# A change to a kernel

A Trainium2 kernel in raw Bass. Each change is traced through the code before it is run; then its result is given, and at the end why.

## The inputs

From the reference program:

~~~python
kernel_name = 'mk_macaron_d2_jaxref_r8_a78b52'
~~~

The reference program's inputs, by name, type and shape:

~~~text
L0_attn_x: float32 [16, 256, 128]
L0_attn_qkv_w: float32 [384, 128]
L0_attn_qkv_b: float32 [384]
L0_attn_out_w: float32 [128, 128]
L0_attn_out_b: float32 [128]
L0_ffn_wqkv: float32 [2, 128, 1536]
L0_ffn_q_scale: float32 [2, 64]
L0_ffn_k_scale: float32 [2, 64]
L0_ffn_wo: float32 [2, 512, 128]
L0_ffn_ln_g: float32 [2, 128]
L0_ffn_ln_b: float32 [2, 128]
L0_ffn_w1: float32 [2, 128, 682]
L0_ffn_b1: float32 [2, 682]
L0_ffn_w2: float32 [2, 341, 128]
L0_ffn_b2: float32 [2, 128]
L1_attn_qkv_weight: float32 [384, 128]
L1_attn_proj_weight: float32 [128, 128]
L1_attn_proj_bias: float32 [128]
L1_ffn_wr: float32 [128, 8]
L1_ffn_br: float32 [8]
L1_ffn_w1: float32 [8, 128, 512]
L1_ffn_b1: float32 [8, 512]
L1_ffn_w2: float32 [8, 512, 128]
L1_ffn_b2: float32 [8, 128]
~~~

## The kernel

This version passes the check below. Parts that the changes do not touch are left out, as marked.

~~~python
from contextlib import ExitStack
import numpy as np
import concourse.bass as bass
from concourse import mybir
F32 = mybir.dt.float32
I32 = mybir.dt.int32
F32R = mybir.dt.float32r
BF16 = mybir.dt.bfloat16
ALU = mybir.AluOpType
ACT = mybir.ActivationFunctionType
AX = mybir.AxisListType.X
SEQS, T, D = 16, 256, 128
LANES = 2
TILES = T // 128
P = 128
HEADS, DH, WIN = 8, 64, 64
INNER = HEADS * DH
HID = int(D * 4 * 2 / 3)
# ... lines 19 to 27 left out
NE, EF = 8, 512
EC = EF // P
TT = SEQS * TILES
BACK = 4
ROWS = TT + NE - 1
# ... lines 33 to 39 stand in the diff
EPS = 1e-5
MASKED = -1e30
LN_SET = "natural_log_exp_and_others"
def shape_constants():
# ... lines 44 to 52 left out
    sign = np.concatenate([-np.ones(DH // 2), np.ones(DH // 2)]).astype(np.float32)
# ... lines 54 to 61 left out
    eye = np.eye(P)
# ... lines 63 to 90 left out
    before = (p < f).astype(np.float32)
# ... lines 92 to 100 left out
def build(nc, io, at):
    ctx = ExitStack()
    with ctx:
        def sb(name, shape, dt=F32, on=ctx):
            return on.enter_context(nc.sbuf_tensor(name, shape, dt))
        def sem(name):
            return ctx.enter_context(nc.semaphore(name))
        lanes = range(LANES)
        PS = ctx.enter_context(nc.psum_tensor("psum", [P, 8, 512], F32))
        R = [PS[:, 4 * L:4 * L + 4, :] for L in lanes]
        X = sb("x_all", [P, SEQS, T])
# ... lines 112 to 114 left out
        sqs = sb("qk_squares", [P, 2048])
# ... lines 116 to 128 left out
        ones = sb("mean_weights", [P, P])
# ... lines 130 to 133 left out
        eye = sb("eye", [P, P])
# ... lines 135 to 179 left out
        before = sb("rows_before", [P, P])
# ... lines 181 to 183 left out
        ids = sb("token_ids", [P, TT], I32)
        spare = sb("spare_ids", [P, SLOTS // P], I32)
# ... lines 186 to 201 left out
        ew = sb("expert_w", [P, NE, EW])
# ... lines 203 to 208 left out
        pos = sb("position", [P, TT], I32)
# ... lines 210 to 212 left out
        eint = sb("expert_counts_int", [P, NE], I32)
        row_ge = sb("row_ge", [P, ROWS, NE])
        row_off = sb("row_offset", [P, ROWS, NE])
# ... lines 216 to 229 stand in the diff
        rest = [fw[:, l, :] for l in range(DEPTH)]
        raw_qkv = work[1][:, 6 * INNER:12 * INNER].rearrange("p (l n) -> p l n", l=2)
        lq = [work[n][:, 0:T] for n in range(2)] + [work[0][:, 6 * T:7 * T]]
# ... lines 233 to 238 left out
        W2, B1, B2 = EF, EF + EC * P, EF + EC * P + EC
        bank = lambda n: R[n // 4][:, n % 4, :]
        x_done = sem("x_done")
        x_loaded, w_loaded, small_loaded, c_loaded = sem("x_loaded"), sem("w_loaded"), sem("small_loaded"), sem("c_loaded")
        ready, xT_ready, xT_sb = sem("ready"), sem("xT_ready"), sem("xT_sb")
        lbw, fold, chain = sem("lbw"), sem("fold"), sem("chain")
        f_y0, f_h, f_qk, f_cp, f_sq, f_cos, f_sin, f_sum, f_ss, f_ssm, f_rn, f_nrm = [sem(f"ffn_{n}") for n in
            ("y0", "h_split", "qk", "qk_sb", "sq", "cos", "sin", "rot", "ss", "ss_max", "rnorm", "qk_norm")]
        f_vsb, f_kT, f_qT, f_kb, f_qsb, f_s, f_smax, f_mlo, f_mT, f_mTs = [sem(f"ffn_{n}") for n in
            ("v_sb", "kT", "qT", "k_bf", "qT_sb", "s", "s_max", "m_lo", "mT", "mT_sb")]
        f_st, f_p, f_den, f_o, f_rec, f_on, f_proj, f_res = [sem(f"ffn_{n}") for n in
            ("st", "p", "den", "o", "rec", "o_norm", "proj", "resid")]
        f_mean, f_cen, f_lsq, f_var, f_rstd, f_norm, f_up, f_g, f_u, f_down, f_res2 = [sem(f"ffn_{n}") for n in
            ("mean", "centered", "squared", "var", "rstd", "normed", "up", "gelu", "gated", "down", "resid2")]
        o_mean, o_cen, o_sq, o_var, o_rstd = [sem(f"pre_{n}") for n in
            ("mean", "centered", "squared", "var", "rstd")]
        act_chain = sem("act_chain")
        lw_loaded, ew_loaded, id_ready, blank = sem("lw_loaded"), sem("ew_loaded"), sem("id_ready"), sem("blank_rows")
        m_mean, m_cen, m_sq, m_var, m_rstd, m_h = [sem(f"moe_{n}") for n in
            ("mean", "centered", "squared", "var", "rstd", "normed")]
        m_routed, m_score, m_rows, m_pick, m_rank, m_base, m_pos, m_tab = [sem(f"moe_{n}") for n in
            ("routed", "score", "rows", "pick", "rank", "base", "position", "tiles")]
# ... lines 261 to 267 stand in the diff
            ("zero", "mean", "centered", "squared", "var", "rstd", "normed", "h_split", "qk", "qk_hi", "qk_split")]
        a_v, a_vs, a_s, a_smax, a_m, a_mT, a_madd, a_st, a_p, a_o, a_oTs = [sem(f"attn_{n}") for n in
            ("v", "v_sb", "s", "s_max", "m_split", "mT", "m_added", "st", "p", "o", "oT_sb")]
        a_rows, a_on, a_oT, a_ocs, a_proj = [sem(f"attn_{n}") for n in
            ("o_rows", "o_norm", "o_cols", "o_cols_sb", "proj")]
        l_mean, l_cen, l_sq, l_var, l_rstd, l_norm, l_qkv, l_relu = [sem(f"lin_{n}") for n in
# ... lines 274 to 285 stand in the diff
            return i % ITEMS // SEQS, i % SEQS
        def const(name):
            return io["consts"][:, at[name][0]:at[name][1]]
        block_ = ctx.enter_context(nc.Block())
        N_C = 5 + 12
# ... lines 291 to 297 stand in the diff
            x_t = io["x"].rearrange("b (n p) d -> p (b n) d", p=P)
            for q in range(4):
                sp.dma_start(xin[:, 8 * q:8 * q + 8, :], x_t[:, 8 * q:8 * q + 8, :]).then_inc(x_loaded, 16)
            sp.wait_ge(ready, 4)
            for l in range(DEPTH):
                sp.dma_start(raw_qkv[:, l, :], io["wqkv"][l]).then_inc(w_loaded, 16)
                r = rest[l]
                for h in range(HEADS):
                    g, q = h // 4, h % 4
                    sp.dma_start(r[32 * q:32 * q + 32, 2 * g * P:(2 * g + 2) * P].rearrange("p (z n) -> p z n", z=2),
                                 io["wo"][l][h * DH:(h + 1) * DH, :].rearrange("(z p) n -> p z n", z=2)).then_inc(w_loaded, 16)
                for g in range(2):
                    a = o2 - o1 + g * HC * P
                    sp.dma_start(r[:, a:a + HID], io["w1"][l][:, g * HID:(g + 1) * HID]).then_inc(w_loaded, 16)
                for c in range(HC):
                    n = min(P, HID - c * P)
                    a = o3 - o1 + c * P
                    sp.dma_start(r[0:n, a:a + P], io["w2"][l][c * P:c * P + n, :]).then_inc(w_loaded, 16)
            sp.wait_ge(x_done, 1)
            sp.dma_start(lw[:, :], io["lin_w"]).then_inc(lw_loaded, 16)
            sp.dma_start(order[:, :, :].rearrange("p t e -> p (t e)"), const("order")).then_inc(lw_loaded, 16)
            sp.dma_start(before[:, :], const("before")).then_inc(lw_loaded, 16)
            sp.dma_start(row_no[:, :, :].rearrange("p r e -> p (r e)"), const("row_no")).then_inc(lw_loaded, 16)
            sp.wait_ge(id_ready, 2)
            for n in range(2):
                for t in range(0, SLOTS // P, 32):
# ... lines 324 to 329 stand in the diff
            sp.dma_start(ew[:, :, 0:W2], io["ew1"].rearrange("e h f -> h e f")).then_inc(ew_loaded, 16)
            for e in range(NE):
                sp.dma_start(ew[:, e, W2:B1].rearrange("p (c n) -> p c n", c=EC),
                             io["ew2"][e].rearrange("(c p) n -> p c n", p=P)).then_inc(ew_loaded, 16)
            for e in range(NE):
                sp.dma_start(ew[:, e, B1:B2], io["eb1"][e].rearrange("(c p) -> p c", p=P), allow_slow_non_contiguous=True)\
                    .then_inc(ew_loaded, 16)
            sp.dma_start(ew[:, :, B2:EW], io["eb2"].partition_broadcast(P)).then_inc(ew_loaded, 16)
            def moe(n):
                sp.wait_ge(m_tab, 2 * n + 2)
                for q in range(3):
# ... lines 341 to 363 stand in the diff
                nonlocal n
                n += 1
                eng.dma_start(dst, src, allow_slow_non_contiguous=True).then_inc(small_loaded, 16)
            load(raw_qk[:, :], io["attn_w"][:, 0:8 * P])
            load(aw_vo[:, :], io["attn_w"][:, 8 * P:10 * P])
            for g, name in enumerate(("bias_q", "bias_k")):
                for r in range(1 + g, 3 + g):
                    load(bias_rows[r:r + 1, g, :].rearrange("a (c p) -> a c p", c=4),
                         io[name].rearrange("p c -> c p").unsqueeze(0))
            load(bv[:, :], io["bias_v"].partition_broadcast(P))
            load(ab[:, :], io["attn_out_b"].rearrange("(p a) -> p a", a=1))
            load(lb_[:, :], io["proj_b"].rearrange("(p a) -> p a", a=1))
            load(lnb[:, :], io["ln_b"].rearrange("l p -> p l"))
            load(lng[:, :], io["ln_g"].rearrange("l p -> p l"))
            load(b2[:, :], io["b2"].rearrange("l p -> p l"))
            for l in range(DEPTH):
                for g in range(2):
                    for c in range(HC):
                        m = min(P, HID - c * P)
                        load(b1[0:m, l, g * HC + c:g * HC + c + 1],
                             io["b1"][l, g * HID + c * P:g * HID + c * P + m].rearrange("(p a) -> p a", a=1))
            load(wr[:, :], io["wr"])
            load(br[:, :], io["br"].partition_broadcast(P))
            assert n == N_SMALL, n
        @block_.gpsimd
        def _(pool):
# ... lines 390 to 395 left out
            pool.memset(ones[:, :], 1.0 / D).then_inc(ready, 1)
# ... lines 397 to 403 left out
            pool.iota(ids[:, :], [[P, TT]], base=0, channel_multiplier=1).then_inc(id_ready, 1)
            pool.iota(spare[:, :], [[P, SLOTS // P]], base=AREA, channel_multiplier=1).then_inc(id_ready, 1)
            def ffn(f):
# ... lines 407 to 417 left out
                def rotated(i, t):
                    pool.wait_ge(f_sin, 2 * i + t + 1)
                    pool.wait_ge(f_cos, 2 * i + t + 1)
                    pool.tensor_tensor(rC[:, t, :], rC[:, t, :], rB[:, t, :], ALU.add).then_inc(f_sum, 1)
                def normed(s):
# ... lines 423 to 425 left out
                    for h, (r, c) in enumerate(halves()):
                        pool.tensor_tensor(Y[r, s, c], ocen[r, :], osq[r, :], ALU.mult).then_inc(f_y0, 1)
# ... lines 428 to 449 left out
            def attn():
                pool.wait_ge(x_done, SEQS)
# ... lines 452 to 463 left out
                        .then_inc(a_h, 1)
            ffn(0)
            attn()
# ... lines 467 to 488 stand in the diff
        def _(act):
            steps = [0]
            def link(ins):
                steps[0] += 1
                ins.then_inc(act_chain, 1)
                act.wait_ge(act_chain, steps[0])
            def ffn(f):
                def copy_qk(i, t):
# ... lines 497 to 500 left out
                    act.activation(rA[:, t, :].rearrange("p (b n) -> p b n", b=2), src, ACT.Copy).then_inc(f_cp, 1)
# ... lines 502 to 505 left out
                def copy_v(i):
                    act.wait_ge(f_qk, 3 * i + 3)
                    act.activation(V[i % 2][:, :, :], PS[:, 5:7, :], ACT.Copy).then_inc(f_vsb, 1)
# ... lines 509 to 513 left out
                def copy_q(i):
                    act.wait_ge(f_qT, i + 1)
                    q = PS[:, 3:5, :]
                    act.activation(qT.rearrange("p (b c) t -> p b (c t)", b=2), q, ACT.Copy)
                    act.activation(qb[:, :, :].rearrange("p (b c) t -> p b (c t)", b=2), q, ACT.Copy).then_inc(f_qsb, 1)
# ... lines 519 to 581 left out
            def attn():
# ... lines 583 to 597 left out
                def o_out(n, r):
                    act.wait_ge(a_o, 2 * n + r + 1)
                    act.activation(OTs[n % 2][:, 2 * r:2 * r + 2, :].rearrange("p c t -> p (c t)"), PS[:, 6, :], ACT.Copy)\
                        .then_inc(a_oTs, 1)
                def o_cols(n):
                    act.wait_ge(a_oT, n + 1)
                    act.activation(ocT, PS[:, 7, 0:T], ACT.Copy).then_inc(a_ocs, 1)
# ... lines 605 to 627 left out
            def m_root(i):
                act.wait_ge(m_var, i + 1)
                link(act.activation(mq[i % 2], PS[:, front_banks(i)[1], :], ACT.Ln, bias=eps[:, 0:1]))
                act.activation(mq[i % 2], mq[i % 2], ACT.Exp, scale=-0.5).then_inc(m_rstd, 1)
            def m_rows_out(i):
                act.wait_ge(m_routed, i + 1)
# ... lines 634 to 639 stand in the diff
                    free(act, m_down, i - 2)
                    for c in range(EC):
                        last = act.activation(gT[i % 3][:, c, :], PS[:, 2 + i % 2, c * P:(c + 1) * P], ACT.Gelu,
                                              bias=wbuf[i % 5][:, B1 + c:B1 + c + 1])
                    last.then_inc(m_g, 1)
                if n == 0:
                    act.preload_act_table_set(LN_SET)
                    for k in range(PAIRS + 2):
                        if k < PAIRS:
                            m_square(k)
                        if 0 <= k - 1 < PAIRS:
# ... lines 651 to 655 left out
            def lin():
# ... lines 657 to 668 left out
                    act.activation(lq[s % 3], PS[:, 2, 0:T], ACT.Relu).then_inc(l_relu, 1)
                def recip(s):
                    act.wait_ge(l_o, s + 1)
# ... lines 672 to 678 stand in the diff
                        m_root(PAIRS + (k - 9) // 2)
                    if k % 2 == 0 and 0 <= k - 10 < SEQS:
                        m_rows_out(PAIRS + (k - 10) // 2)
# ... lines 682 to 691 left out
            load(eye[:, :], const("eye"))
            load(stage[:, :], io["consts"][:, 0:N_STAGE])
# ... lines 694 to 696 left out
            for l in range(DEPTH):
                for g, name in enumerate(("q_scale", "k_scale")):
                    load(scl[:, l, g, 0, :], io[name][l].partition_broadcast(P))
                    for s_ in range(2):
                        a_, b_ = 32 * s_, 32 - 32 * s_
                        load(scl[:, l, g, 1, a_:a_ + 32], io[name][l, b_:b_ + 32].partition_broadcast(P))
            act.wait_ge(ready, 11)
            act.wait_ge(xT_sb, 8)
# ... lines 705 to 711 left out
        def _(dve):
            steps = [0]
            def link(ins):
                steps[0] += 1
                ins.then_inc(chain, 1)
                dve.wait_ge(chain, steps[0])
# ... lines 718 to 734 left out
            for q in range(8):
                dve.wait_ge(xT_ready, q + 1)
                dve.tensor_copy(X[:, 2 * q:2 * q + 2, :].rearrange("p s t -> p (s t)"), R[q // 4][:, q % 4, :])\
                    .then_inc(xT_sb, 1)
# ... lines 739 to 763 left out
            def ffn(f):
# ... lines 765 to 768 left out
                def o_norm(i, a):
                    dve.wait_ge(f_o, 2 * i + a + 1)
                    dve.wait_ge(f_rec, 2 * i + a + 1)
                    dve.tensor_tensor(OT[:, 2 * a:2 * a + 2, :], PS[:, (4, 2)[a], :].rearrange("p (z t) -> p z t", z=2),
                                      rec[:, a, :].unsqueeze(1).to_broadcast([P, 2, T]), ALU.mult).then_inc(f_on, 1)
# ... lines 774 to 781 left out
                def sums(i, t):
                    dve.wait_ge(f_sq, 2 * i + t + 1)
                    dve.tensor_reduce(sm[0][:, 16 * t:16 * t + 16], sq[:, t, :].rearrange("p (g d) -> p g d", d=DH), AX,
                                      ALU.add).then_inc(f_ss, 1)
# ... lines 786 to 788 left out
                def qk_norm(i, t):
# ... lines 790 to 792 left out
                    dve.tensor_tensor(c_, c_, sm[0][:, 96 + 16 * t:112 + 16 * t].unsqueeze(2).to_broadcast([P, 16, DH]),
                                      ALU.mult).then_inc(f_nrm, 1)
# ... lines 795 to 828 left out
                def y_normed(i):
                    dve.wait_ge(f_rstd, i + 1)
                    dve.tensor_tensor(ycen[:, :], ycen[:, :], ysq[:, :], ALU.mult).then_inc(f_norm, 1)
# ... lines 832 to 839 left out
                def resid2(i):
# ... lines 841 to 846 left out
                    if l == DEPTH - 1:
# ... lines 848 to 851 left out
                        last.then_inc(x_done, 1)
                def x_center(n):
                    dve.wait_ge(o_mean, n + 1)
                    free(dve, f_y0, 2 * n)
                    dve.tensor_tensor(ocen[:, :], X[:, n % SEQS, :], PS[:, 7, T:2 * T], ALU.subtract).then_inc(o_cen, 1)
# ... lines 857 to 897 left out
            def attn():
                def center(n):
                    dve.wait_ge(a_mean, n + 1)
                    dve.tensor_tensor(cen[n % 2][:, :], X[:, n, :], PS[:, 7, 0:T], ALU.subtract).then_inc(a_cen, 1)
                def normed(n):
                    dve.wait_ge(a_rstd, n + 1)
                    dve.tensor_tensor(cen[n % 2][:, :], cen[n % 2][:, :], sqr[1][:, :], ALU.mult).then_inc(a_norm, 1)
                def low(n, g):
                    dve.wait_ge(a_hi, 2 * n + g + 1)
                    q_ = (qs, ks)[g][n % 3].rearrange("p (b c) t -> p b (c t)", b=2)
                    dve.scalar_tensor_tensor(out=q_, in0=q_.bitcast(F32), scalar=(lo_q, lo_k)[g][:, 0:1], in1=PS[:, 2:4, :],
                                             op0=ALU.mult, op1=ALU.add).then_inc(a_split, 1)
                def v_out(n):
                    dve.wait_ge(a_v, n + 1)
                    dve.tensor_tensor(Vs[n % 3][:, :, :, 0:ADH], PS[:, 7, 0:T].rearrange("p (t h d) -> p t h d", t=TILES, h=AH),
                                      bv[:, :].rearrange("p (h d) -> p h d", h=AH).unsqueeze(1)
                                      .to_broadcast([P, TILES, AH, ADH]), ALU.add).then_inc(a_vs, 1)
# ... lines 915 to 924 left out
                def m_add(k):
                    dve.wait_ge(a_mT, k + 1)
                    q_ = qs[k % 3].rearrange("p (b c) t -> p b (c t)", b=2)
                    dve.tensor_tensor(q_, q_.bitcast(F32), PS[:, 2:4, :], ALU.add).then_inc(a_madd, 1)
                def o_norm(n):
# ... lines 930 to 933 left out
                    dve.tensor_tensor(ocat.rearrange("p t (h d) -> p t h d", h=AH), o_[:, :, :, 0:ADH],
                                      rec_.unsqueeze(3).to_broadcast([P, TILES, AH, ADH]), ALU.mult).then_inc(a_on, 1)
                def x_out(n):
                    dve.wait_ge(a_proj, n + 1)
                    dve.scalar_tensor_tensor(out=X[:, n, :], in0=PS[:, 7, 0:T], scalar=ab[:, 0:1], in1=X[:, n, :],
                                             op0=ALU.add, op1=ALU.add).then_inc(x_done, 1)
# ... lines 940 to 962 left out
            def m_center(i):
                k = i % PAIRS
                dve.wait_ge(m_mean, i + 1)
                dve.tensor_tensor(mh[i % 3], X[:, 2 * k:2 * k + 2, :].rearrange("p s t -> p (s t)"),
                                  PS[:, front_banks(i)[0], :], ALU.subtract).then_inc(m_cen, 1)
            def m_normed(i):
                dve.wait_ge(m_rstd, i + 1)
                dve.tensor_tensor(mh[i % 3], mh[i % 3], mq[i % 2], ALU.mult).then_inc(m_h, 1)
# ... lines 971 to 983 left out
            def m_position(i):
# ... lines 985 to 991 left out
                dve.tensor_tensor(base[:, :], base[:, :], PS[:, b, 12 * NE:13 * NE], ALU.add).then_inc(m_base, 1)
                dve.wait_ge(m_base, i + 1)
            def moe(n):
                def tiles():
# ... lines 996 to 1002 left out
                    link(dve.tensor_tensor_scan(pend, pad, pad, 0.0, ALU.add, ALU.bypass))
                    link(dve.tensor_tensor(row_ge[:, :, :], row_no[:, :, :], every(pend), ALU.is_ge))
                    link(dve.tensor_reduce(rowf[:, 0, :], row_ge[:, :, :], AX, ALU.add))
                    dve.tensor_scalar(rowe[:, :], rowf[:, 0, :], float(NE - 1), None, ALU.min).then_inc(m_tab, 1)
                    link(dve.tensor_tensor(pbeg, pend, pad, ALU.subtract))
                    link(dve.scalar_tensor_tensor(out=at_, in0=pbeg, scalar=-float(P), in1=first[:, :], op0=ALU.mult,
                                                  op1=ALU.add))
                    link(dve.tensor_tensor(step[:, 0:NE - 1], at_[:, 1:NE], at_[:, 0:NE - 1], ALU.subtract))
                    link(dve.tensor_tensor(row_off[:, :, :], row_ge[:, :, :], every(step), ALU.mult))
                    link(dve.tensor_reduce(rowf[:, 1, :], row_off[:, :, :], AX, ALU.add))
                    dve.wait_ge(m_tab, 2 * n + 1)
                    dve.scalar_tensor_tensor(out=rows[:, :], in0=row_no[:, :, 0], scalar=float(P), in1=rowf[:, 1, :],
                                             op0=ALU.mult, op1=ALU.add).then_inc(m_tab, 1)
                if n == 0:
                    link(dve.tensor_copy(base[:, :], first[:, :]))
                    for k in range(PAIRS + 3):
                        if k < PAIRS:
                            m_center(k)
                        if 0 <= k - 1 < PAIRS:
                            m_normed(k - 1)
                        if 0 <= k - 2 < PAIRS:
# ... lines 1024 to 1027 left out
                def weights(i):
                    j = i % ROWS
                    free(dve, m_y, i - 4)
                    e = dve.value_load(rowe[0:1, j:j + 1], min_val=0, max_val=NE - 1)
                    dve.tensor_copy(wbuf[i % 5], ew[:, bass.ds(e, 1), :].rearrange("p a n -> p (a n)"))
                def x_T(i):
                    dve.wait_ge(m_xt, i + 1)
                    free(dve, m_up, i - 1)
                    dve.tensor_copy(xT[i % 2][:, :], PS[:, i % 2, 0:P]).then_inc(m_xT, 1)
# ... lines 1037 to 1044 stand in the diff
                for k in range(ROWS + 3):
                    i = n * ROWS + k
                    if k < ROWS:
                        x_T(i)
                    if k >= 3:
# ... lines 1050 to 1056 stand in the diff
            def lin():
                def center(s):
                    dve.wait_ge(l_mean, s + 1)
                    free(dve, l_qkv, s - 2)
                    dve.tensor_tensor(lcen[s % 3], X[:, s, :], PS[:, 0, 0:T], ALU.subtract).then_inc(l_cen, 1)
                def normed(s):
                    dve.wait_ge(l_rstd, s + 1)
                    dve.tensor_tensor(lcen[s % 3], lcen[s % 3], sqr[s % 2][:, :], ALU.mult).then_inc(l_norm, 1)
                def masked(s):
                    dve.wait_ge(l_kv, s + 1)
                    free(dve, l_proj, s - 1)
                    dve.tensor_tensor(lB[s % 2][:, 0:P], PS[:, 4, 0:P], block[:, :], ALU.mult)
                    dve.tensor_scalar(lB[s % 2][:, P:2 * P], block[:, :], PS[:, 4, P:P + 1], None, ALU.mult)\
                        .then_inc(l_mask, 1)
                def o_norm(s):
                    dve.wait_ge(l_rec, s + 1)
                    dve.tensor_tensor(lout[s % 2], PS[:, 5, T:2 * T], lden[s % 2], ALU.mult).then_inc(l_on, 1)
                def x_out(s):
                    dve.wait_ge(l_proj, s + 1)
                    dve.scalar_tensor_tensor(out=X[:, s, :], in0=PS[:, 4, T:2 * T], scalar=lb_[:, 0:1], in1=X[:, s, :],
                                             op0=ALU.add, op1=ALU.add).then_inc(x_done, 1)
                link(dve.tensor_copy(base[:, :], first[:, :]))
                for k in range(SEQS + 10):
                    if k % 2 == 0 and 0 <= k - 10 < SEQS:
                        m_picked(PAIRS + (k - 10) // 2)
                    if k % 2 == 1 and 0 <= k - 11 < SEQS:
                        m_position(PAIRS + (k - 11) // 2)
# ... lines 1084 to 1089 left out
                    if k % 2 == 1 and 0 <= k - 9 < SEQS:
                        m_normed(PAIRS + (k - 9) // 2)
# ... lines 1092 to 1095 left out
                    if k % 2 == 1 and 0 <= k - 7 < SEQS:
                        m_center(PAIRS + (k - 7) // 2)
# ... lines 1098 to 1102 left out
            link(dve.tensor_copy(beforeb[:, :], before[:, :]))
            link(dve.memset(onesb[:, :], 1.0))
            link(dve.tensor_scalar(first[:, :], order[:, 0, :], -float(AREA), float(NE * AREA), ALU.mult, ALU.add))
# ... lines 1106 to 1115 stand in the diff
            for q in range(8):
                if q % 2 == 0:
                    pe.wait_ge(x_loaded, 16 * 4)
                for n in range(4):
                    last = pe.transpose(R[q // 4][:, q % 4, n * P:(n + 1) * P], xin[:, 4 * q + n, :], eye[:, :])
                last.then_inc(xT_ready, 1)
            pe.wait_ge(w_loaded, 16 * N_W * DEPTH)
            pe.wait_ge(small_loaded, 16 * N_SMALL)
            pe.wait_ge(xT_sb, 8)
            for l in range(DEPTH):
                for c in range(2 * HC):
                    a = o2 - o1 + c * P
                    last = pe.matmul(R[0][:, l, c:c + 1], rest[l][:, a:a + P], lnb[:, l:l + 1], start=True, stop=True)
# ... lines 1129 to 1134 left out
            def ffn(f):
                def qk_T(i):
                    free(pe, f_p, 3 * i - 1)
                    for t in range(TILES):
                        pe.wait_ge(f_nrm, 2 * i + t + 1)
                        for c in range(4):
                            o = (c % 2) * T + t * P
                            last = pe.transpose(PS[:, 5 + c // 2, o:o + P], rC[:, t, INNER + c * P:INNER + (c + 1) * P],
                                                eye[:, :])
# ... lines 1144 to 1259 left out
                def y_mean(i):
                    _, s = layer_of(i)
                    pe.wait_ge(f_res, i + 1)
                    pe.matmul(PS[:, 7, T:2 * T], ones[:, :], Y[:, s, 0:T], start=True, stop=True).then_inc(f_mean, 1)
                def y_var(i):
                    pe.wait_ge(f_lsq, i + 1)
                    pe.matmul(PS[:, 7, T:2 * T], ones[:, :], ysq[:, :], start=True, stop=True).then_inc(f_var, 1)
# ... lines 1267 to 1284 left out
                def x_mean(n):
                    free(pe, o_rstd, n)
                    free(pe, f_mTs, f * ITEMS + n % SEQS - 1)
                    pe.matmul(PS[:, 7, T:2 * T], ones[:, :], X[:, n % SEQS, :], start=True, stop=True).then_inc(o_mean, 1)
                def x_var(n):
                    pe.wait_ge(o_sq, n + 1)
                    free(pe, f_res2, f * ITEMS + max(n % SEQS - 2, 0))
                    pe.matmul(PS[:, 7, T:2 * T], ones[:, :], osq[:, :], start=True, stop=True).then_inc(o_var, 1)
# ... lines 1293 to 1329 left out
            def attn():
                def mean(n):
                    free(pe, a_vs, n - 1)
                    free(pe, a_rstd, n)
                    pe.matmul(PS[:, 7, 0:T], ones[:, :], X[:, n, :], start=True, stop=True).then_inc(a_mean, 1)
                def var(n):
                    pe.wait_ge(a_sq, n + 1)
                    pe.matmul(PS[:, 7, 0:T], ones[:, :], sqr[0][:, :], start=True, stop=True).then_inc(a_var, 1)
# ... lines 1338 to 1435 left out
                pe.wait_ge(x_done, SEQS)
# ... lines 1437 to 1458 left out
            def m_mean_(i):
                k = i % PAIRS
                pe.wait_ge(x_done, SEQS * 3 if i < PAIRS else SEQS * 4 + 2 * k + 2)
                if i < PAIRS:
# ... lines 1463 to 1465 left out
                pe.matmul(PS[:, front_banks(i)[0], :], ones[:, :], X[:, 2 * k:2 * k + 2, :].rearrange("p s t -> p (s t)"),
                          start=True, stop=True).then_inc(m_mean, 1)
            def m_var_(i):
                pe.wait_ge(m_sq, i + 1)
                free(pe, m_rstd, i)
                pe.matmul(PS[:, front_banks(i)[1], :], ones[:, :], mq[i % 2], start=True, stop=True).then_inc(m_var, 1)
            def m_router(i):
# ... lines 1473 to 1485 stand in the diff
                pe.matmul(PS[:, b, 8 * NE:12 * NE], beforeb[:, :], pk[:, :, :].rearrange("p t e -> p (t e)"),
                          start=True, stop=False, skip_group_check=True)
                for t in range(3):
                    pe.matmul(PS[:, b, (9 + t) * NE:12 * NE], onesb[:, :],
                              pk[:, t, :].unsqueeze(1).to_broadcast([P, 3 - t, NE]), start=False, stop=t == 2,
                              skip_group_check=True)
                for t in range(4):
                    last = pe.matmul(PS[:, b, 12 * NE:13 * NE], onesb[:, :], pk[:, t, :], start=False, stop=t == 3,
                                     skip_group_check=True)
# ... lines 1495 to 1503 stand in the diff
                    for c in range(EC):
                        last = pe.matmul(PS[:, 2 + i % 2, c * P:(c + 1) * P], wbuf[i % 5][:, c * P:(c + 1) * P],
                                         xT[i % 2][:, :], start=True, stop=True)
                    last.then_inc(m_up, 1)
                def down(i):
                    pe.wait_ge(m_g, i + 1)
                    free(pe, m_y, i - 1)
                    for c in range(EC):
                        last = pe.matmul(PS[:, 4 + i % 2, 0:P], gT[i % 3][:, c, :],
                                         wbuf[i % 5][:, W2 + c * P:W2 + (c + 1) * P], start=c == 0, stop=c == EC - 1)
                    last.then_inc(m_down, 1)
                if n == 0:
                    for k in range(PAIRS + 3):
                        if k < PAIRS:
                            m_mean_(k)
                        if 0 <= k - 1 < PAIRS:
                            m_var_(k - 1)
                        if 0 <= k - 2 < PAIRS:
# ... lines 1522 to 1524 left out
                for k in range(ROWS + 3):
                    i = n * ROWS + k
                    if k < ROWS:
                        turn(i)
                    if k >= 3:
# ... lines 1530 to 1536 stand in the diff
                        pe.wait_ge(x_done, SEQS * (3 + 2 * n) + s - 3)
                    for t in range(TILES):
                        last = pe.transpose(bank(s % 4)[:, t * P:(t + 1) * P], yin[:, TILES * s + t, :], eye[:, :])
                    last.then_inc(m_yT, 1)
            def lin():
                wq, wkv, wp = 0, P, 3 * P
                def mean(s):
                    free(pe, l_cen, s)
                    free(pe, l_rstd, s - 1)
                    pe.matmul(PS[:, 0, 0:T], ones[:, :], X[:, s, :], start=True, stop=True).then_inc(l_mean, 1)
                def var(s):
                    pe.wait_ge(l_sq, s + 1)
                    pe.wait_ge(l_cen, min(s + 2, SEQS))
                    pe.matmul(PS[:, 0, T:2 * T], ones[:, :], sqr[s % 2][:, :], start=True, stop=True).then_inc(l_var, 1)
# ... lines 1551 to 1557 left out
                def kv(s):
                    pe.wait_ge(l_relu, s + 1)
                    free(pe, l_mask, s)
                    free(pe, x_done, SEQS * 4 + s - 2 if s > 2 else 0)
# ... lines 1562 to 1572 left out
                def proj(s):
                    pe.wait_ge(l_on, s + 1)
                    free(pe, x_done, SEQS * 4 + s)
                    pe.matmul(PS[:, 4, T:2 * T], lw[:, wp:wp + P], lout[s % 2], start=True, stop=True).then_inc(l_proj, 1)
                pe.wait_ge(x_done, SEQS * 4)
                for k in range(SEQS + 9):
# ... lines 1579 to 1590 left out
                    if k % 2 == 1 and 0 <= k - 9 < SEQS:
                        m_router(PAIRS + (k - 9) // 2)
                    if k % 2 == 1 and 0 <= k - 7 < SEQS:
                        m_mean_(PAIRS + (k - 7) // 2)
                    if k % 2 == 0 and 0 <= k - 8 < SEQS:
# ... lines 1596 to 1601 stand in the diff
            pe.wait_ge(lw_loaded, 64)
# ... lines 1603 to 1615 stand in the diff
    f = {k: np.ascontiguousarray(a) for k, a in inputs.items()}
    consts, at = shape_constants()
    w = f["L0_attn_qkv_w"].reshape(AH, 3, ADH, D)
    bias = f["L0_attn_qkv_b"].reshape(AH, 3, ADH)
    slots_w = np.zeros((2, AH, SLOT, D), w.dtype)
# ... lines 1621 to 1625 left out
    attn_w = np.concatenate([slots_w.reshape(-1, D), w[:, 2].reshape(-1, D), f["L0_attn_out_w"]], 0).T
# ... lines 1627 to 1637 left out
    io = {k: nc.dram_tensor(f"in_{k}", a.shape, F32, kind="ExternalInput").ap() for k, a in arrays.items()}
    io["out"] = nc.dram_tensor("out_0", (SEQS, T, D), F32, kind="ExternalOutput").ap()
    build(nc, io, at)
    r = run_bass_kernel_spmd(nc, [{f"in_{k}": a for k, a in arrays.items()}], core_ids=[0])
    return r.results[0]["out_0"]
~~~

## The check

Each version is built for the chip and then run in the instruction-level simulator with its race detector on. The run must end, and the outputs must be finite and agree with the reference within bounds. A version can fail by a data race, a semaphore race, a deadlock, NaN or inf, wrong values, a read of memory that it has not written, or a refusal by the build. The simulator fills memory that was never written with NaN and refuses most reads of bytes that still belong to an earlier tile.

## Change 1, to the kernel above

~~~diff
--- before.py
+++ after.py
@@ -33,7 +33,9 @@
 AREA = SEQS * T
 SLOTS = (NE - 1) * AREA + ROWS * P
 HW = D + 1
+HX = HW + D
 PAIRS = SEQS // 2
+XT = 8
 EW = EF + EC * P + EC + D
 LH = 32
 LDH = D // LH
@@ -216,14 +218,15 @@
         rowf = sb("row_f", [P, 2, ROWS])
         rowe = sb("row_expert", [P, ROWS], I32)
         rows = sb("row_start", [P, ROWS], I32)
-        hrow = [sb(f"rows{n}", [P, 4, HW]) for n in range(3)]
+        hrow = [sb(f"rows{n}", [P, 4, HX]) for n in range(3)]
         mh = [work[1][:, 2048 + 512 * n:2560 + 512 * n] for n in range(3)]
         mq = [work[1][:, 3584 + 512 * n:4096 + 512 * n] for n in range(2)]
         yin = work[1][:, 0:TT * D].rearrange("p (t d) -> p t d", d=D)
         wbuf = [work[0][:, EW * n:EW * (n + 1)] for n in range(5)]
-        xtile = [sb(f"tile_x{n}", [P, HW]) for n in range(6)]
+        xtile = [sb(f"tile_x{n}", [P, HX]) for n in range(XT)]
         xT = [sb(f"tile_xT{n}", [P, P]) for n in range(2)]
-        gT = [sb(f"tile_g{n}", [P, EC, P]) for n in range(3)]
+        gT = [sqs[:, 512 * n:512 * n + 512].rearrange("p (c t) -> p c t", c=EC) for n in range(3)]
+        ysum = [sb(f"tile_y_sum{n}", [P, D]) for n in range(2)]
         yrow = [sb(f"tile_y{n}", [P, D]) for n in range(4)]
         o1, o2, o3 = 0, 4 * P, 4 * P + 2 * HC * P
         xin = work[0][:, 0:4096].rearrange("p (n d) -> p n d", d=D)
@@ -261,7 +264,8 @@
         m_scat = [sem(f"moe_scattered{n}") for n in range(3)]
         m_xt, m_xT, m_up, m_g, m_down, m_y, m_yT = [sem(f"moe_{n}") for n in
             ("tile_t", "tile_T", "up", "gelu", "down", "y", "y_T")]
-        m_xin = [sem(f"moe_tile_in{n}") for n in range(6)]
+        m_xin = [sem(f"moe_tile_in{n}") for n in range(XT)]
+        m_xrow = sem("moe_x_rows")
         m_yout = [sem(f"moe_y_out{n}") for n in range(4)]
         m_back = [sem(f"moe_back{n}") for n in range(BACK)]
         a_zero, a_mean, a_cen, a_sq, a_var, a_rstd, a_norm, a_h, a_qk, a_hi, a_split = [sem(f"attn_{n}") for n in
@@ -274,12 +278,13 @@
             ("mean", "centered", "squared", "var", "rstd", "normed", "qkv", "relu")]
         l_kv, l_mask, l_o, l_rec, l_on, l_proj = [sem(f"lin_{n}") for n in
             ("kv", "masked", "o", "rec", "o_norm", "proj")]
-        stored = sem("stored")
         def free(eng, done, n):
             if n > 0:
                 eng.wait_ge(done, n)
         def halves():
             return ((slice(0, 64), slice(0, T)), (slice(64, P), slice(1, T + 1)))
+        def rows_done(i):
+            return i + 1 if i < PAIRS else PAIRS + 2 * (i - PAIRS + 1)
         def front_banks(i):
             return (0, 1, 4 + i % 2, 2 + i % 2) if i < PAIRS else (7, 7, 6, 1)
         def layer_of(i):
@@ -291,7 +296,8 @@
         N_W = 6 + HEADS
         N_SMALL = 26
         N_EW = 2 * NE + 2
-        h_area = [nc.dram_tensor(f"h_area{n}", (SLOTS, HW), F32).ap() for n in range(2)]
+        h_area = [nc.dram_tensor(f"h_area{n}", (SLOTS, (HW, HX)[n]), F32).ap() for n in range(2)]
+        out_rows = io["out"].rearrange("b t d -> (b t) d")
         y_tokens = nc.dram_tensor("y_tokens", (AREA + SLOTS, D), F32).ap()
         @block_.sync
         def _(sp):
@@ -324,6 +330,8 @@
                     m = min(32, SLOTS // P - t)
                     area = h_area[n][t * P:(t + m) * P, :].rearrange("(t p) d -> p t d", p=P)
                     sp.dma_start(area[:, :, 0:D], ones[:, :].unsqueeze(1).to_broadcast([P, m, D])).then_inc(blank, 16)
+                    if n == 1:
+                        sp.dma_start(area[:, :, HW:HX], ones[:, :].unsqueeze(1).to_broadcast([P, m, D])).then_inc(blank, 16)
                     sp.dma_start(area[:, :, D:HW], spare[:, t:t + m].bitcast(F32).unsqueeze(2),
                                  allow_slow_non_contiguous=True).then_inc(blank, 16)
             sp.wait_ge(x_done, SEQS * 3)
@@ -341,23 +349,19 @@
                     sp.wait_ge(m_scat[q], 64 * len(range(q, PAIRS * (n + 1), 3)))
                 for j in range(ROWS):
                     i = n * ROWS + j
-                    if i >= 6:
-                        sp.wait_ge(m_yout[(i - 6) % 4], 16 * ((i - 6) // 4 + 1))
+                    if i >= XT:
+                        sp.wait_ge(m_yout[(i - XT) % 4], 16 * ((i - XT) // 4 + 1))
                     r = sp.value_load(rows[0:1, j:j + 1], min_val=0, max_val=SLOTS - P)
-                    sp.dma_start(xtile[i % 6][:, :], h_area[n][bass.ds(r, P), :]).then_inc(m_xin[i % 6], 16)
+                    sp.dma_start(xtile[i % XT][:, 0:(HW, HX)[n]], h_area[n][bass.ds(r, P), :]).then_inc(m_xin[i % XT], 16)
                 for q in range(4):
                     sp.wait_ge(m_yout[q], 16 * len(range(q, ROWS * (n + 1), 4)))
-                y_t = y_tokens[0:AREA, :].rearrange("(t p) d -> p t d", p=P)
-                for q in range(BACK):
-                    m = TT // BACK
-                    sp.dma_start(yin[:, q * m:(q + 1) * m, :], y_t[:, q * m:(q + 1) * m, :]).then_inc(m_back[q], 16)
+                if n == 0:
+                    y_t = y_tokens[0:AREA, :].rearrange("(t p) d -> p t d", p=P)
+                    for q in range(BACK):
+                        m = TT // BACK
+                        sp.dma_start(yin[:, q * m:(q + 1) * m, :], y_t[:, q * m:(q + 1) * m, :]).then_inc(m_back[q], 16)
             moe(0)
             moe(1)
-            out_t = io["out"].rearrange("b (n p) d -> p (b n) d", p=P)
-            for q in range(8):
-                sp.wait_ge(xT_sb, q + 9)
-                sp.dma_start(out_t[:, 4 * q:4 * q + 4, :], xin[:, 4 * q:4 * q + 4, :]).then_inc(stored, 16)
-            sp.wait_ge(stored, 16 * 8)
         def load_small(eng):
             n = 0
             def load(dst, src):
@@ -467,22 +471,27 @@
             ffn(1)
             def moe(n):
                 if n == 0:
-                    pool.wait_ge(blank, 16 * 2 * 2 * (-(-(SLOTS // P) // 32)))
+                    pool.wait_ge(blank, 16 * 5 * (-(-(SLOTS // P) // 32)))
                 for k in range(PAIRS):
                     i = n * PAIRS + k
-                    pool.wait_ge(m_rows, i + 1)
+                    pool.wait_ge(m_rows, rows_done(i))
                     pool.wait_ge(m_pos, i + 1)
                     for t in range(4):
                         o = 4 * k + t
-                        pool.indirect_dma_start(out=h_area[n], in_=hrow[i % 3][:, t, :], in_offset=None,
+                        pool.indirect_dma_start(out=h_area[n], in_=hrow[i % 3][:, t, 0:(HW, HX)[n]], in_offset=None,
                                                 out_offset=bass.IndirectOffsetOnAxis(ap=pos[:, o:o + 1], axis=0))\
                             .then_inc(m_scat[i % 3], 16)
                 for j in range(ROWS):
                     i = n * ROWS + j
                     pool.wait_ge(m_y, i + 1)
-                    to = xtile[i % 6][:, D:HW].bitcast(I32)
-                    pool.indirect_dma_start(out=y_tokens, out_offset=bass.IndirectOffsetOnAxis(ap=to, axis=0),
-                                            in_=yrow[i % 4][:, :], in_offset=None, bounds_check=AREA - 1, oob_is_err=False).then_inc(m_yout[i % 4], 16)
+                    to = xtile[i % XT][:, D:HW].bitcast(I32)
+                    off = bass.IndirectOffsetOnAxis(ap=to, axis=0)
+                    if n == 0:
+                        pool.indirect_dma_start(out=y_tokens, out_offset=off, in_=yrow[i % 4][:, :], in_offset=None)\
+                            .then_inc(m_yout[i % 4], 16)
+                    else:
+                        pool.indirect_dma_start(out=out_rows, out_offset=off, in_=yrow[i % 4][:, :], in_offset=None,
+                                                bounds_check=AREA - 1, oob_is_err=False).then_inc(m_yout[i % 4], 16)
             moe(0)
             moe(1)
         @block_.scalar
@@ -634,6 +643,10 @@
                 free(act, m_scat[i % 3], 64 * (i // 3))
                 act.activation(hrow[i % 3][:, :, 0:D], PS[:, front_banks(i)[2], :].rearrange("p (t d) -> p t d", t=4),
                                ACT.Copy).then_inc(m_rows, 1)
+            def m_x_out(i):
+                act.wait_ge(m_xrow, i - PAIRS + 1)
+                act.activation(hrow[i % 3][:, :, HW:HX], PS[:, front_banks(i)[2], :].rearrange("p (t d) -> p t d", t=4),
+                               ACT.Copy).then_inc(m_rows, 1)
             def moe(n):
                 def gelu(i):
                     act.wait_ge(m_up, i + 1)
@@ -672,7 +685,9 @@
                     link(act.activation(lden[s % 2], PS[:, 5, 0:T], ACT.Ln, bias=tiny[:, 0:1]))
                     act.activation(lden[s % 2], lden[s % 2], ACT.Exp, scale=-1.0).then_inc(l_rec, 1)
                 act.preload_act_table_set(LN_SET)
-                for k in range(SEQS + 9):
+                for k in range(SEQS + 10):
+                    if k % 2 == 1 and 0 <= k - 11 < SEQS:
+                        m_x_out(PAIRS + (k - 11) // 2)
                     if k % 2 == 0 and 0 <= k - 8 < SEQS:
                         m_square(PAIRS + (k - 8) // 2)
                     if k % 2 == 1 and 0 <= k - 9 < SEQS:
@@ -1037,8 +1052,14 @@
                 def y_out(i):
                     dve.wait_ge(m_down, i + 1)
                     free(dve, m_yout[i % 4], 16 * (i // 4))
-                    dve.tensor_tensor(yrow[i % 4][:, :], PS[:, 4 + i % 2, 0:P], wbuf[i % 5][:, B2:EW], ALU.add)\
-                        .then_inc(m_y, 1)
+                    if n == 0:
+                        dve.tensor_tensor(yrow[i % 4][:, :], PS[:, 4 + i % 2, 0:P], wbuf[i % 5][:, B2:EW], ALU.add)\
+                            .then_inc(m_y, 1)
+                    else:
+                        dve.wait_ge(m_y, i - 1)
+                        link(dve.tensor_tensor(ysum[i % 2][:, :], PS[:, 4 + i % 2, 0:P], wbuf[i % 5][:, B2:EW], ALU.add))
+                        dve.scalar_tensor_tensor(out=yrow[i % 4][:, :], in0=ysum[i % 2][:, :], scalar=0.5,
+                                                 in1=xtile[i % XT][:, HW:HX], op0=ALU.mult, op1=ALU.add).then_inc(m_y, 1)
                 dve.wait_ge(m_tab, 2 * n + 2)
                 dve.wait_ge(ew_loaded, 16 * N_EW)
                 weights(n * ROWS)
@@ -1050,7 +1071,7 @@
                         y_out(i - 3)
                     if k + 1 < ROWS:
                         weights(i + 1)
-                for s in range(SEQS):
+                for s in range(SEQS if n == 0 else 0):
                     dve.wait_ge(m_yT, n * SEQS + s + 1)
                     dve.scalar_tensor_tensor(out=X[:, s, :], in0=bank(s % 4)[:, 0:T], scalar=0.5, in1=X[:, s, :],
                                              op0=ALU.mult, op1=ALU.add).then_inc(x_done, 1)
@@ -1106,10 +1127,6 @@
             moe(0)
             lin()
             moe(1)
-            for q in range(8):
-                dve.wait_ge(xT_ready, q + 9)
-                dve.tensor_copy(xin[:, 4 * q:4 * q + 4, :].rearrange("p n d -> p (n d)"), R[q // 4][:, q % 4, :])\
-                    .then_inc(xT_sb, 1)
         @block_.tensor
         def _(pe):
             pe.wait_ge(c_loaded, 16 * N_C)
@@ -1473,13 +1490,19 @@
                 _, _, b, c = front_banks(i)
                 ahead = 2 if i < PAIRS else 1
                 pe.wait_ge(m_h, i + 1)
-                free(pe, m_rows, i + 1 - ahead)
+                free(pe, m_rows, rows_done(i - ahead) if i >= ahead else 0)
                 free(pe, m_base, i + 1 - ahead)
                 for t in range(4):
                     h_ = mh[i % 3][:, t * P:(t + 1) * P]
                     pe.matmul(PS[:, c, t * NE:(t + 1) * NE], h_, wr[:, :], start=True, stop=True)
                     last = pe.transpose(PS[:, b, t * P:(t + 1) * P], h_, eye[:, :])
                 last.then_inc(m_routed, 1)
+            def m_x_rows(i):
+                pe.wait_ge(m_rows, rows_done(i) - 1)
+                for t in range(4):
+                    last = pe.transpose(PS[:, front_banks(i)[2], t * P:(t + 1) * P],
+                                        X[:, 2 * (i % PAIRS) + t // 2, (t % 2) * P:(t % 2 + 1) * P], eye[:, :])
+                last.then_inc(m_xrow, 1)
             def m_ranks(i):
                 b, pk = front_banks(i)[3], pickb[i % 2]
                 pe.wait_ge(m_pick, i + 1)
@@ -1495,9 +1518,9 @@
                 last.then_inc(m_rank, 1)
             def moe(n):
                 def turn(i):
-                    pe.wait_ge(m_xin[i % 6], 16 * (i // 6 + 1))
+                    pe.wait_ge(m_xin[i % XT], 16 * (i // XT + 1))
                     free(pe, m_xT, i - 1)
-                    pe.transpose(PS[:, i % 2, 0:P], xtile[i % 6][:, 0:D], eye[:, :]).then_inc(m_xt, 1)
+                    pe.transpose(PS[:, i % 2, 0:P], xtile[i % XT][:, 0:D], eye[:, :]).then_inc(m_xt, 1)
                 def up(i):
                     pe.wait_ge(m_xT, i + 1)
                     free(pe, m_g, i - 1)
@@ -1530,7 +1553,7 @@
                         down(i - 3)
                     if 0 <= k - 1 < ROWS:
                         up(i - 1)
-                for s in range(SEQS):
+                for s in range(SEQS if n == 0 else 0):
                     i = n * SEQS + s
                     pe.wait_ge(m_back[s * BACK // SEQS], 16 * (n + 1))
                     if s >= 4:
@@ -1596,6 +1619,7 @@
                         m_var_(PAIRS + (k - 8) // 2)
                     if k % 2 == 0 and 0 <= k - 10 < SEQS:
                         m_ranks(PAIRS + (k - 10) // 2)
+                        m_x_rows(PAIRS + (k - 10) // 2)
             ffn(0)
             attn()
             ffn(1)
@@ -1603,13 +1627,6 @@
             moe(0)
             lin()
             moe(1)
-            pe.wait_ge(x_done, SEQS * 6)
-            for q in range(8):
-                for n in range(4):
-                    m = 4 * q + n
-                    last = pe.transpose(R[q // 4][:, q % 4, n * P:(n + 1) * P], X[:, m // 2, (m % 2) * P:(m % 2 + 1) * P],
-                                        eye[:, :])
-                last.then_inc(xT_ready, 1)
 def kernel(**inputs):
     import concourse.bacc as bacc
     from concourse.bass_utils import run_bass_kernel_spmd
~~~

### Trace

1. The hunks, in order.
- Constants: HX = 257 and XT = 8 are added.
- Buffers: `hrow` widens to 257 and `xtile` becomes 8 of 257. `gT` moves into `sqs`, and `ysum` (2) is new.
- Semaphores: `m_xin` becomes 8, `m_xrow` is new, `stored` goes. `rows_done` is a new helper.
- DRAM: `h_area[1]` is 257 wide, and `out_rows` is a view of the output.
- SP: a third blank fill for area 1, an eight-slot tile ring, read-back only for n == 0, and the final store removed.
- Pool: the blank count, `rows_done`, and scatter to `y_tokens` or `out_rows`.
- ACT: `m_x_out`, with the lin loop one trip longer.
- DVE: a two-step `y_out` for n == 1, with the residual and final copy removed.
- PE: `m_x_rows`, a new free in `m_router`, the ring index, and the final transposes removed.

2. Sizes. ROWS = 32 + 7 = 39, AREA = 4096, SLOTS = 28672 + 4992 = 33664 and SLOTS/P = 263, so each area takes 9 fill groups. Area 0 has 2 DMAs per group and area 1 has 3, giving 45. Pool waits for `16 * 5 * 9` = 720 = 16 × 45. The fills cover columns 0:128, 128 and 129:257, so all 257 words of each row are written before any scatter. The count is exact.

3. Space. `hrow` adds 3·4·128·4 = 6144 B and `xtile` goes from 3096 to 8224 B (+5128). `ysum` adds 1024 and `gT` frees 6144. The net growth is 6152 B per partition. The full total cannot be formed from the printed lines. Semaphores counted from the printed names come to about 144, below the 256 on the core, of which some are reserved.

4. Is `gT` in `sqs[:, 0:1536]` still in use by an earlier phase? The ffn squares are consumed before x_done reaches 48. The first gelu waits `m_up`, hence `m_xT`, `m_xin`, and the scatters of normed rows that follow `x_done` 48. For moe(1), the last `m_mean_(15)` waits 64 + 14 + 2 = 80, so every lin update is finished before the gathers. Between the two, PE enters lin only after `x_done` 64, which follows all moe(0) tiles. Lines 112 to 128 do not print every alias of `sqs`, but any lin use falls inside those bounds. Three slots of 512 words end at 1536, below 2048.

5. `m_rows` numbering. ACT emits values 1..8 for pairs 0..7. In lin, `m_rows_out(8)` at k=10 makes 9 and `m_x_out(8)` at k=11 makes 10. `m_rows_out(9)` at k=12 makes 11 and `m_x_out(9)` at k=13 makes 12. `rows_done(8)` = 10, `rows_done(9)` = 12 and `rows_done(15)` = 24. With SEQS+10 = 26 trips, the last `m_x_out` is k=25, giving (25-11)//2 = 7, pair 15. PE runs 25 trips, and k=24 gives `m_x_rows(15)`. Both sides have eight calls.

6. Bank 6, shared by row copy, X transposes and the next router. `m_x_rows(8)` waits m_rows ≥ 9, so ACT has read the normed rows. `m_x_out(8)` waits `m_xrow` ≥ 1. `m_router(9)` frees on `rows_done(8)` = 10, so it writes after the second read. `m_router(8)` waits `rows_done(7)` = 8. For pairs below 8 with ahead = 2, i=2 gives `rows_done(0)` = 1, equal to the old i+1-2. No PE write can meet an ACT read in that bank.

7. Does ACT's wait at the start of k=11 close a cycle? It needs the end of PE k=10. That needs `m_rows_out(8)` in ACT k=10, and `m_pick` from `m_picked(8)`, first in DVE k=10. `m_picked(8)` follows `m_routed(8)` from PE k=9. ACT k=11 already needed `m_var_(9)` from PE k=10 through `m_root(9)`. All new edges point to earlier trips. Some lin stage lines are left out.

8. Does `m_x_rows` read the right, final X? Pair 8 reads sequences 0 and 1, halves t%2. `m_mean_(8)` on PE waited x_done ≥ 66, so `x_out(0)` and `x_out(1)` completed; pair 15 had waited 80. Tile t of pair k has ids column 4k+t, that is sequence 2k+t//2 and half t%2, so data and id agree. Nothing writes X after lin, because the moe(1) residual loop is now empty.

9. `hrow` reuse. `m_rows_out(i)` waits `m_scat[i % 3]` at 64·(i//3), before `m_x_out(i)` on the same in-order engine. Pair 11 waits 192 on slot 2, which is pairs 2, 5 and 8. Pair 8's scatter needs only m_rows 10 and its position, both earlier. Pool waits for both halves before reading 257 words. In moe(0) it reads only 0:129, so the unwritten tail is not touched. The id column's writer is in left-out lines and its index is unchanged.

10. Tile ring. At i=8 SP waits `m_yout[0]` ≥ 16, tile 0's scatter. At i=39 it waits for tile 31: slot 3, 16·8 = 128. At i=77 it waits for tile 69: slot 1, 16·18 = 288. That scatter follows `m_y`, so DVE's read of the residual columns and Pool's id read are both finished. PE waits `16 * (i // 8 + 1)` on its own slot semaphore, and a slot has one load in flight. The Trainium skill's DMA page warns that increments of two DMAs sharing a semaphore can mix; here the reuse waits prevent that.

11. `y_out` for n == 1. At i=39, `m_y` ≥ 38 holds. At i=41, `m_y` ≥ 40 means tile 39's read of `ysum[1]` completed. `link` makes the sum visible before the second operation, as the VectorE page demands for a same-engine read after write. Residual columns were loaded under `m_xin`, which PE waited on before the chain to `m_down`. The first operation has one PSUM input and the second has two SBUF tensors, all from partition 0. `yrow` waits 16·(39//4) = 144 on slot 3, matching tiles 3..35. PE's `free(pe, m_y, i - 1)` still covers the PSUM bank, since `m_y` follows the sum.

12. Destinations. For n == 0 without a bounds check, the greatest id is 4096 + 33664 - 1, the last row of `y_tokens`. Spare ids are unique. For n == 1, ids ≥ 4096 are dropped by `bounds_check=AREA - 1`. Row 128·tile + p of `out_rows` is b·256 + n·128 + p, the same token order. The value is 0.5·(down + bias) + x, the arithmetic of the removed residual.

13. Removed blocks. PE and DVE both skip the second `m_yT` exchange, and SP skips the second `m_back`. No remaining printed wait needs x_done 96, `xT_sb` 16 or `stored`. SP finally waits all 78 scatters on the four `m_yout` semaphores, so the output has landed at the end.

14. The riskiest new access is the second write of bank 6 in `m_x_rows`. It is closed by `pe.wait_ge(m_rows, rows_done(i) - 1)` on one side and the router's `rows_done(i - ahead)` on the other. The unprinted items include the exact SBUF total and the aliases of `sqs`; nothing printed turns either into a fault. The forecast is a pass.

Verdict before the run: it passes the check (chance of passing: 84 in 100).

### Result

The version passed the check. It also gave the right result on a Trainium2 chip.

## Why change 1 passed

A near version failed with a data race:

~~~text
RaceCondition: Single-core race (core 0)
WRITE(tile_y_sum) without proper synchronization with prior op READ(tile_y_sum) which is DVE instruction #2669, but this WRITE is only synchronized with DVE instructions through #2668.
Prior Instruction I-14134 : DVE TensorScalarPtr wait:S[chain]>=354 out=[dt.float32@tile_y3_set:[[128, 128], [1, 128]]] in=[dt.float32@tile_y_sum_set:[[128, 128], [1, 128]], 0.5, dt.float32@tile_x7_set+129:[[257, 128], [1, 128]]] op0=AluOpType.mult reverse0=False op1=AluOpType.add reverse1=False apply_transpose=False is_tensor_scalar_addr=False is_scalar_tensor_tensor=True is_tensor_tensor_scan=False negate_second_output=False  update:S[moe_y]++1
[cut]
~~~

From that version to this one:

~~~diff
--- before.py
+++ after.py
@@ -227,5 +227,5 @@
         xT = [sb(f"tile_xT{n}", [P, P]) for n in range(2)]
         gT = [sqs[:, 512 * n:512 * n + 512].rearrange("p (c t) -> p c t", c=EC) for n in range(3)]
-        ysum = sb("tile_y_sum", [P, D])
+        ysum = [sb(f"tile_y_sum{n}", [P, D]) for n in range(2)]
         yrow = [sb(f"tile_y{n}", [P, D]) for n in range(4)]
         o1, o2, o3 = 0, 4 * P, 4 * P + 2 * HC * P
@@ -1057,6 +1057,7 @@
                             .then_inc(m_y, 1)
                     else:
-                        link(dve.tensor_tensor(ysum[:, :], PS[:, 4 + i % 2, 0:P], wbuf[i % 5][:, B2:EW], ALU.add))
-                        dve.scalar_tensor_tensor(out=yrow[i % 4][:, :], in0=ysum[:, :], scalar=0.5,
+                        dve.wait_ge(m_y, i - 1)
+                        link(dve.tensor_tensor(ysum[i % 2][:, :], PS[:, 4 + i % 2, 0:P], wbuf[i % 5][:, B2:EW], ALU.add))
+                        dve.scalar_tensor_tensor(out=yrow[i % 4][:, :], in0=ysum[i % 2][:, :], scalar=0.5,
                                                  in1=xtile[i % XT][:, HW:HX], op0=ALU.mult, op1=ALU.add).then_inc(m_y, 1)
                 dve.wait_ge(m_tab, 2 * n + 2)
~~~

The easiest place to break is the second `y_out` branch, where DVE writes `ysum`, reads it, then writes it again for the next tile.

In the near version every tile used the one `tile_y_sum`. `link` made each sum wait for itself on `chain`, so the following read was safe. Nothing ordered that read before the next tile's write. The message says this: the prior op is the `TensorScalarPtr` reading `tile_y_sum`, DVE instruction #2669, with `update:S[moe_y]++1`, while the write is synchronized only through #2668. #2668 is likely the linked sum.

The deciding rule, from the message, is that program order on DVE does not order a write after an earlier read.

Here `ysum[i % 2]` moves the reuse distance to two tiles, and `dve.wait_ge(m_y, i - 1)` proves that tile i - 2 has finished its read. For tile 41 the wait is 40, the count once tile 39 is done. PE's `free(pe, m_y, i - 1)` before `m_down` implies the same count, so the second buffer may be what matters most; neither half alone was run. With one buffer, that PE wait at the next tile i + 1 demands only `m_y` ≥ i, which leaves tile i's read uncovered.

The trace in hindsight. The forecast was right. Step 11 decided it: it found the two-tile reuse of `ysum` and the wait for 38 at tile 39 and 40 at tile 41.

Step 7 is false in "All new edges point to earlier trips". `m_x_rows(8)` in PE trip 10 waits for `m_rows_out(8)` in ACT trip 10, and `m_router(9)` in PE trip 11 waits for `m_x_out(8)` in ACT trip 11. Both are same-trip edges. The second forms no cycle because `m_x_out` stands first in ACT's trip and needs only PE trip 10.

Step 14 ranked bank 6 as riskiest, while the near version failed at `ysum`.

Steps 3, 4 and 7 rested partly on left-out lines; the pass settles the space total, the aliases of `sqs` and the absence of a deadlock.

To carry over. When one DVE operation is split in two through a scratch tile reused per loop trip, check that a semaphore wait orders the second operation's read before the next write to the same slot, as well as the write before the read.
